# A change to a kernel

A Trainium2 kernel in Tile for eight cores. Each change is traced through the code before it is run; then its result is given, and at the end why.

## The inputs

From the reference program:

~~~python
kernel_name = 'mk_flamingo_gated_d1_seqx_r8_667950'
~~~

The reference program's inputs, by name, type and shape, before any split over the cores:

~~~text
x: bfloat16 [4, 256, 256]
ctx_512: bfloat16 [4, 256, 64]
g_xattn: bfloat16 [1]
g_ffn: bfloat16 [1]
L0_xattn_W_k: bfloat16 [64, 64]
L0_xattn_b_k: bfloat16 [64]
L0_xattn_ln_gamma: bfloat16 [256]
L0_xattn_ln_beta: bfloat16 [256]
L0_ffn_gate_w: bfloat16 [256, 8]
L0_ffn_gate_b: bfloat16 [8]
L0_ffn_w1: bfloat16 [8, 256, 1024]
L0_ffn_b1: bfloat16 [8, 1024]
L0_ffn_w2: bfloat16 [8, 1024, 256]
L0_ffn_b2: bfloat16 [8, 256]
~~~

## The kernel

This version passes the check below.

~~~python
from contextlib import ExitStack
import ml_dtypes
import numpy as np
from concourse import bass, mybir
from concourse.kernels.custom_comms.operand import get_peer_info
from concourse.libnrt import PhysicalAddress
from concourse.libnrt_rust import logical_to_physical_core_id
F32 = mybir.dt.float32
BF16 = mybir.dt.bfloat16
ACT = mybir.ActivationFunctionType
ALU = mybir.AluOpType
AX = mybir.AxisListType
ENG = mybir.EngineType
NB, S, D, F, E = 4, 256, 256, 1024, 8
LE = 4
NS = LE - 1
CAP = 100
P = 128
CA = 160
def input_shard_spec():
    return {
        "x": (("core_a", "core_b"), None, None),
        "ctx_512": (("core_a", "core_b"), None, None),
        "L0_ffn_w1": ("hbm", None, None),
        "L0_ffn_b1": ("hbm", None),
        "L0_ffn_w2": ("hbm", None, None),
        "L0_ffn_b2": ("hbm", None),
    }
def to_rank0(arm):
    rank0 = logical_to_physical_core_id(arm.logical - arm.logical % 8, arm.node_id_4)
    return get_peer_info(arm.pa, PhysicalAddress.from_phys(rank0, node_id=arm.node_id_4))
def kernel(tc, ins, outs):
    nc = tc.nc
    ins = {k: h[tuple(slice(None) for _ in h.shape)] for k, h in ins.items()}
    x_d, ctx_d = ins["x"], ins["ctx_512"]
    out = outs[0][:, :, :]
    v, a, g, pe, sp = nc.vector, nc.scalar, nc.gpsimd, nc.tensor, nc.sync
    ident_d = nc.inline_tensor(np.eye(P, dtype=ml_dtypes.bfloat16), name="ident_const")
    route_d = nc.inline_tensor(np.concatenate(
        [np.triu(np.ones((P, P))), np.tile(np.arange(1, S + 1), (P, 1))], axis=1).astype(ml_dtypes.bfloat16), name="route_const")
    with (
        tc.sbuf_pool(name="const", bufs=1) as cp,
        tc.sbuf_pool(name="work", bufs=2) as wp,
        tc.psum_pool(name="ps", bufs=7) as psa,
        tc.psum_pool(name="pw", bufs=1) as psw,
        tc.manual_schedule(engines={ENG.PE, ENG.Activation, ENG.DVE, ENG.SP, ENG.Pool}),
        ExitStack() as stack,
    ):
        x_sb = cp.tile([P, 2, D], BF16, name="x_sb")
        ctx_sb = cp.tile([P, 2, 64], BF16, name="ctx_sb")
        wk_sb = cp.tile([P, 64], BF16, name="wk_sb")
        ident = cp.tile([P, P], BF16, name="ident")
        gam = cp.tile([64, 256], BF16, name="gam")
        bet = cp.tile([P, 256], BF16, name="bet")
        gg = cp.tile([P, 2], BF16, name="gg")
        b1r = cp.tile([32, P], BF16, name="b1r")
        b2 = cp.tile([P, LE, D], BF16, name="b2")
        gw = cp.tile([P, 2, E], BF16, name="gw")
        gb = cp.tile([P, E], BF16, name="gb")
        route = cp.tile([P, P + S], BF16, name="route")
        tri, iota = route[:, 0:P], route[:, P:P + S]
        w1 = [cp.tile([P, 2, F], BF16, name=f"w1_{e}") for e in range(LE)]
        w2 = [cp.tile([P, 8, D], BF16, name=f"w2_{e}") for e in range(LE)]
        sp.dma_start(out=ctx_sb[:], in_=ctx_d[0].rearrange("(t p) d -> p t d", p=P))
        sp.dma_start(out=ident[:], in_=ident_d[:, :])
        sp.dma_start(out=x_sb[:, 0, :], in_=x_d[0, 0:P, :])
        sp.dma_start(out=x_sb[:, 1, :], in_=x_d[0, P:S, :])
        sp.dma_start(out=gg[:, 0:1], in_=ins["g_xattn"].unsqueeze(0).broadcast_to([P, 1]))
        sp.dma_start(out=bet[:], in_=ins["L0_xattn_ln_beta"].unsqueeze(0).broadcast_to([P, 256]))
        sp.dma_start(out=gw[:], in_=ins["L0_ffn_gate_w"].rearrange("(k p) e -> p k e", p=P))
        def load_w1(e):
            sp.dma_start(out=w1[e][:], in_=ins["L0_ffn_w1"][e].rearrange("(k p) f -> p k f", p=P))
        def load_w2(e, c0=0, c1=8):
            sp.dma_start(out=w2[e][:, c0:c1, :], in_=ins["L0_ffn_w2"][e, c0 * P:c1 * P, :].rearrange("(c p) d -> p c d", p=P))
        load_w1(0)
        sp.dma_start(out=b1r[:], in_=ins["L0_ffn_b1"].rearrange("e (c p) -> (e c) p", p=P))
        sp.dma_start(out=gb[:], in_=ins["L0_ffn_gate_b"].unsqueeze(0).broadcast_to([P, E]))
        sp.dma_start(out=route[:], in_=route_d[:, :])
        load_w2(0)
        for e in range(1, LE):
            load_w1(e)
        for e in range(1, LE):
            if e == LE - 1:
                load_w2(e, 0, 4)
                load_w2(e, 4, 8)
            else:
                load_w2(e)
            if e == 1:
                sp.dma_start(out=b2[:], in_=ins["L0_ffn_b2"].unsqueeze(0).broadcast_to([P, LE, D]))
        g.dma_start(out=wk_sb[0:64, :], in_=ins["L0_xattn_W_k"])
        g.dma_start(out=gam[:], in_=ins["L0_xattn_ln_gamma"].unsqueeze(0).broadcast_to([64, 256]))
        g.dma_start(out=gg[:, 1:2], in_=ins["g_ffn"].unsqueeze(0).broadcast_to([P, 1]))
        near, far = range(1, 4), range(4, 8)
        pieces = [(far, 0, 0, P), (near, 0, 0, D), (far, 0, P, D - P),
                  (near, 1, 0, CA), (far, 1, 0, CA), (near, 1, CA, D - CA), (far, 1, CA, D - CA)]
        every = [cp.tile([P, len(ranks), n], BF16, name=f"every{i}") for i, (ranks, t, c0, n) in enumerate(pieces)]
        fin = [cp.tile([P, 4, D], BF16, name=f"fin{t}") for t in range(2)]
        a.preload_act_table_set("natural_log_exp_and_others")
        negj = cp.tile([P, 256], BF16, name="negj")
        v.memset(negj[:], -1.0 / 256)
        ones = cp.tile([P, P], BF16, name="ones")
        v.memset(ones[:], 1.0)
        cT, gram, tt, ttg, oT0, oT1 = (cp.tile([P, n], BF16, name=name) for name, n in (
            ("cT", 256), ("gram", 64), ("tt", 256), ("ttg", 256), ("oT0", P), ("oT1", P)))
        oT = [oT0, oT1]
        for x in (wk_sb, gram, cT, oT0, tt, ttg, oT1):
            v.memset(x[64:P, :], 0.0)
        first_e = (v.partition_id() % 2) * LE
        pid = nc.partition_id([ENG.Activation, ENG.DVE, ENG.SP])
        warm_ps = psw.tile([P, 2, 256], F32, name="warm_ps", tag="w")
        def warm(n, m=2):
            for _ in range(n):
                pe.matmul(warm_ps[:, 0:m, :], negj[:, 0:P], negj[:].unsqueeze(1).broadcast_to([P, m, 256]), start=True, stop=True)
        warm(4)
        m_ps = psa.tile([64, 1], F32, name="m_ps", tag="a")
        for k in range(2):
            pe.matmul(m_ps[:], ctx_sb[:, k, :], negj[:, 0:1], start=k == 0, stop=k == 1)
        ctxm_ps = psa.tile([P, 64], F32, name="ctxm_ps", tag="a")
        for k in range(2):
            pe.matmul(ctxm_ps[:], negj[:, 0:P], ctx_sb[:, k, :], start=k == 0, stop=k == 1)
        cT_ps = psa.tile([64, 256], F32, name="cT_ps", tag="a")
        for k in range(2):
            pe.matmul(cT_ps[:, k * P:(k + 1) * P], ctx_sb[:, k, :], ident[:], start=True, stop=True)
        g_ps = psa.tile([64, 64], F32, name="g_ps", tag="a")
        pe.matmul(g_ps[:], wk_sb[:], wk_sb[:], start=True, stop=True)
        mneg = cp.tile([64, 1], F32, name="mneg")
        v.tensor_copy(mneg[:], m_ps[:])
        ctxc = cp.tile([P, 2, 64], BF16, name="ctxc")
        v.tensor_tensor(ctxc[:], ctx_sb[:], ctxm_ps[:].unsqueeze(1).broadcast_to([P, 2, 64]), ALU.add)
        a.activation(cT[0:64, :], cT_ps[:], ACT.Identity, bias=mneg[:])
        v.tensor_copy(gram[0:64, :], g_ps[:])
        xT_ps, xT, o_ps, z_ps, zg_ps = [], [], [], [], []
        for t in range(2):
            xT_ps.append(psa.tile([P, 2, P], BF16, name=f"xT_ps{t}", tag="a"))
            xT.append(cp.tile([P, 2, P], BF16, name=f"xT{t}"))
        mv = cp.tile([P, 2, 2], F32, name="mv")
        st = cp.tile([P, 2, 6], F32, name="st")
        epx = cp.tile([P, 2], F32, name="epx")
        def x_transposes(t):
            for jt in range(2):
                pe.transpose(xT_ps[t][:, jt, :], x_sb[:, t, jt * P:(jt + 1) * P], ident[:])
        def eps_keys(t):
            v.bn_aggr(mv[:, t, :], st[:, t, :])
            v.tensor_scalar(epx[:, t:t + 1], mv[:, t, 1:2], 1e-5, 256e-6, ALU.add, ALU.mult)
        def o_mm(t):
            o_ps.append(psa.tile([64, P], F32, name=f"o_ps{t}", tag="a"))
            for jt in range(2):
                pe.matmul(o_ps[t][:], ctxc[:, jt, :], xT[t][:, jt, :], start=jt == 0, stop=jt == 1)
        def z_mm(t):
            z_ps.append(psa.tile([P, 256], F32, name=f"z_ps{t}", tag="a"))
            pe.matmul(z_ps[t][:], oT[t][:], tt[:], start=True, stop=True)
        def zg_mm(t):
            zg_ps.append(psa.tile([P, 256], F32, name=f"zg_ps{t}", tag="a"))
            pe.matmul(zg_ps[t][:], oT[t][:], ttg[:], start=True, stop=True)
        t_ps = [psa.tile([64, 256], F32, name=f"t_ps{i}", tag="a") for i in range(2)]
        tg = cp.tile([P, 2], F32, name="tg")
        tg0 = cp.tile([P, 2], F32, name="tg0")
        hf = cp.tile([P, 1], F32, name="hf")
        tgn = cp.tile([P, 1], F32, name="tgn")
        nm1 = cp.tile([P, 2], F32, name="nm1")
        hm1 = cp.tile([P, 2], F32, name="hm1")
        x_transposes(0)
        v.tensor_copy(xT[0][:], xT_ps[0][:])
        x_transposes(1)
        a.copy(xT[1][:], xT_ps[1][:])
        pe.matmul(t_ps[0][:], gram[:], cT[:], start=True, stop=True)
        v.bn_stats(st[:, 0, :], x_sb[:, 0, :])
        a.copy(tt[0:64, :], t_ps[0][:])
        o_mm(0)
        v.tensor_copy(oT[0][0:64, :], o_ps[0][:])
        pe.matmul(t_ps[1][:], gram[:], cT[:], start=True, stop=True)
        o_mm(1)
        z_mm(0)
        v.tensor_tensor(ttg[0:64, :], t_ps[1][:], gam[:], ALU.mult)
        a.copy(oT[1][0:64, :], o_ps[1][:])
        a.activation(tg0[:], gg[:], ACT.Exp, scale=2.0)
        eps_keys(0)
        zg_mm(0)
        z_mm(1)
        zg_mm(1)
        v.bn_stats(st[:, 1, :], x_sb[:, 1, :])
        g.tensor_scalar(tg0[:], tg0[:], 1.0, None, ALU.add)
        v.reciprocal(tg0[:], tg0[:])
        eps_keys(1)
        l_ps = psa.tile([P, 5, E], F32, name="l_ps", tag="a")
        for t in range(2):
            for k in range(2):
                pe.matmul(l_ps[:, t, :], xT[t][:, k, :], gw[:, k, :], start=k == 0, stop=k == 1)
        for k in range(2):
            pe.matmul(l_ps[:, 4, :], ones[:], gw[:, k, :], start=k == 0, stop=k == 1)
        warm(1)
        b1_ps = psa.tile([P, 32], BF16, name="b1_ps", tag="a")
        pe.transpose(b1_ps[:], b1r[:], ident[:32, :32])
        b1 = cp.tile([P, 32], F32, name="b1")
        def col(name):
            return [cp.tile([P, 1], F32, name=f"{name}{t}") for t in range(2)]
        def wide(name, dt=F32):
            return [cp.tile([P, 256], dt, name=f"{name}{t}") for t in range(2)]
        sz, rs, nmx, sm, s1, r1 = (col(n) for n in ("sz", "rs", "nmx", "sm", "s1", "r1"))
        u, ex, xc, x1c, xh, h = wide("u"), wide("ex", BF16), wide("xc"), wide("x1c", BF16), wide("xh"), wide("h", BF16)
        junk = cp.tile([P, 256], F32, name="junk")
        junkv = cp.tile([P, 256], F32, name="junkv")
        xe = col("xe")
        xx = cp.tile([P, 2], F32, name="xx")
        tgs = cp.tile([P, 1], F32, name="tgs")
        def key_norm(t):
            a.activation(junk[:], z_ps[t][:], ACT.Square, accum_out=sz[t][:])
            a.activation(rs[t][:], sz[t][:], ACT.Ln, scale=1.0 / 256, bias=epx[:, t:t + 1])
            a.activation(rs[t][:], rs[t][:], ACT.Exp, scale=-0.5)
        def logits(t):
            v.scalar_tensor_tensor(u[t][:], zg_ps[t][:], rs[t][:], bet[:], ALU.mult, ALU.add)
            if t == 0:
                v.tensor_scalar(tgs[:], tgn[:], tgn[:], 1e-5, ALU.mult, ALU.add)
            else:
                v.tensor_scalar(xx[:], mv[:, :, 1], tgs[:], None, ALU.add)
            v.tensor_reduce(nmx[t][:], u[t][:], AX.X, ALU.max, negate=True)
        def softmax_exp(t):
            a.activation(ex[t][:], u[t][:], ACT.Exp, bias=nmx[t][:], accum_out=sm[t][:])
        dg = cp.tile([P, P], BF16, name="dg")
        def residual(t):
            v.scalar_tensor_tensor(x1c[t][:], ex[t][:], sm[t][:], xc[t][:], ALU.mult, ALU.add)
        def mean_squares(t):
            a.activation(junk[:], ex[t][:], ACT.Square, scale=1.0 / 16, accum_out=s1[t][:])
        def sum_reciprocal(t):
            v.reciprocal(sm[t][:], sm[t][:])
        def cross(t):
            v.scalar_tensor_tensor(junkv[:], ex[t][:], 2.0 / 256, xc[t][:], ALU.mult, ALU.mult, accum_out=xe[t][:])
        def factor(t):
            v.tensor_scalar(sm[t][:], sm[t][:], tg[:, 0:1], None, ALU.mult)
        def moment(t):
            v.tensor_scalar(s1[t][:], s1[t][:], sm[t][:], xe[t][:], ALU.mult, ALU.add)
        def norm2(t):
            a.activation(r1[t][:], s1[t][:], ACT.Ln, scale=sm[t][:], bias=xx[:, t:t + 1])
            a.activation(r1[t][:], r1[t][:], ACT.Exp, scale=-0.5)
        g.tensor_scalar(tg[:], tg0[:], -2.0, 1.0, ALU.mult, ALU.add)
        g.tensor_scalar(tgn[:], tg[:, 0:1], 1.0 / 256, None, ALU.mult)
        g.tensor_scalar(nm1[:], mv[:, :, 0], tgn[:], -1.0, ALU.add, ALU.mult)
        g.tensor_scalar(xc[0][:], x_sb[:, 0, :], nm1[:, 0:1], None, ALU.add)
        g.tensor_scalar(xc[1][:], x_sb[:, 1, :], nm1[:, 1:2], None, ALU.add)
        g.tensor_scalar(hf[:], tg[:, 1:2], 0.5, None, ALU.mult)
        g.tensor_scalar(hm1[:], nm1[:], -0.5, None, ALU.mult)
        for e in every[:2]:
            g.memset(e[:], 0.0)
        key_norm(0)
        logits(0)
        key_norm(1)
        lx = cp.tile([P, 2, E], F32, name="lx")
        a.copy(lx[:], l_ps[:, 0:2, :])
        softmax_exp(0)
        a.copy(b1[:], b1_ps[:])
        logits(1)
        mean_squares(0)
        sum_reciprocal(0)
        cross(0)
        factor(0)
        softmax_exp(1)
        mean_squares(1)
        moment(0)
        norm2(0)
        sum_reciprocal(1)
        cross(1)
        factor(1)
        residual(0)
        exT, exT_ps = [], []
        for t in range(2):
            exT.append(cp.tile([P, 2, P], BF16, name=f"exT{t}"))
            exT_ps.append(psa.tile([P, 2, P], BF16, name=f"exT_ps{t}", tag="a"))
        def ex_transposes(t):
            for k in range(2):
                pe.transpose(exT_ps[t][:, k, :], ex[t][:, k * P:(k + 1) * P], ident[:])
            a.copy(exT[t][:], exT_ps[t][:])
        def ex_logits(t):
            for k in range(2):
                pe.matmul(l_ps[:, 2 + t, :], exT[t][:, k, :], gw[:, k, :], start=k == 0, stop=k == 1)
        ex_transposes(0)
        warm(2)
        ex_transposes(1)
        warm(2)
        warm(1, 1)
        hT = cp.tile([P, 2, S], BF16, name="hT")
        def h_transposes(t):
            if t == 0:
                for k, copy in enumerate((v.tensor_copy, a.copy)):
                    hT_ps = psa.tile([P, P], F32, name="hT_ps0", tag="a")
                    pe.matmul(hT_ps[:], x1c[0][:, k * P:(k + 1) * P], dg[:], start=True, stop=True)
                    copy(hT[:, k, 0:P], hT_ps[:])
                for i in range(2):
                    ex_logits(i)
                warm(1)
            else:
                hT_ps = psa.tile([P, 2, P], BF16, name="hT_ps1", tag="a")
                for k in range(2):
                    pe.transpose(hT_ps[:, k, :], h[t][:, k * P:(k + 1) * P], ident[:])
                v.tensor_copy(hT[:, :, P:S], hT_ps[:])
        acc, b2c = wide("acc"), wide("b2c")
        y = wide("y", BF16)
        hid = [cp.tile([P, 8, S], BF16, name=f"hid{e}") for e in range(1)]
        def up_mm(ph, e, ft, t0, n):
            for k in range(2):
                pe.matmul(ph, w1[e][:, k, ft * P:(ft + 1) * P], hT[:, k, t0:t0 + n], start=k == 0, stop=k == 1)
        def down_mm(po, t, fts, c0=0, n=D):
            for ft in fts:
                pe.matmul(po[:], hid[0][:, ft, t * P:(t + 1) * P], w2[0][:, ft, c0:c0 + n], start=ft == 0, stop=ft == 7)
        v.tensor_scalar(dg[:], ident[:], r1[0][:], None, ALU.mult)
        moment(1)
        residual(1)
        a.activation(r1[1][:], s1[1][:], ACT.Ln, scale=sm[1][:], bias=xx[:, 1:2])
        h_transposes(0)
        a.activation(r1[1][:], r1[1][:], ACT.Exp, scale=-0.5)
        a.preload_act_table_set("gelu_apprx_tanh_and_others")
        for e in every[2:]:
            g.memset(e[:], 0.0)
        cc = stack.enter_context(tc.collective(
            replica_groups=[list(range(8))], shared_outs=[e[:] for e in every], sems=len(pieces)))
        lg = cp.tile([P, 2, E], F32, name="lg")
        for t in range(2):
            v.scalar_tensor_tensor(lg[:, t, :], l_ps[:, 4, :], nm1[:, t:t + 1], lx[:, t, :], ALU.mult, ALU.add)
        v.tensor_scalar(h[1][:], x1c[1][:], r1[1][:], None, ALU.mult)
        for t in range(2):
            v.scalar_tensor_tensor(lg[:, t, :], l_ps[:, 2 + t, :], sm[t][:], lg[:, t, :], ALU.mult, ALU.add)
        for t in range(2):
            v.scalar_tensor_tensor(lg[:, t, :], lg[:, t, :], r1[t][:], gb[:], ALU.mult, ALU.add)
        ph0 = [[psa.tile([P, 4, P], F32, name="ph", tag="a"), psa.tile([P, 4, P], F32, name="ph", tag="a")],
               [psa.tile([P, 4, P], F32, name="ph", tag="a"), psw.tile([P, 4, P], F32, name="ph", tag="w")]]
        def up0(t, ft):
            up_mm(ph0[t][ft // 4][:, ft % 4, :], 0, ft, t * P, P)
        def gelu0(t, ft):
            a.activation(hid[0][:, ft, t * P:(t + 1) * P], ph0[t][ft // 4][:, ft % 4, :], ACT.Gelu_apprx_tanh, bias=b1[:, ft:ft + 1])
        for ft in range(8):
            up0(0, ft)
            if ft == 1:
                h_transposes(1)
                v.tensor_scalar(h[0][:], x1c[0][:], r1[0][:], None, ALU.mult)
        for ft in range(4):
            up0(1, ft)
        for t in range(2):
            g.tensor_scalar(xh[t][:], x1c[t][:], 0.5, hm1[:, t:t + 1], ALU.mult, ALU.add)
        mx = cp.tile([P, 2, 8], F32, name="mx")
        hs = cp.tile([P, 2], F32, name="hs")
        th = cp.tile([P, 2, E], F32, name="th")
        ge = cp.tile([P, 2, E], F32, name="ge")
        comb = cp.tile([P, 2, E], F32, name="comb")
        cl = cp.tile([P, 2, LE], F32, name="cl")
        for t in range(2):
            v.max(mx[:, t, :], lg[:, t, :])
        sel = cp.tile([P, 2, NS], BF16, name="sel")
        routed = cp.tile([P, 2, NS], F32, name="routed")
        place = cp.tile([P, 2, NS], F32, name="place")
        count = cp.tile([1, 1], mybir.dt.int32, name="count")
        v.tensor_tensor(sel[:], lg[:, :, bass.ds(first_e + 1, NS)], mx[:, :, 1:2].broadcast_to([P, 2, NS]), ALU.is_ge)
        v.tensor_tensor(hs[:], mx[:, :, 0], mx[:, :, 1], ALU.add)
        v.tensor_copy(routed[:], sel[:])
        v.scalar_tensor_tensor(th[:], hs[:].unsqueeze(2).broadcast_to([P, 2, E]), -0.5, lg[:], ALU.mult, ALU.add)
        v.tensor_tensor(ge[:], lg[:], mx[:, :, 1:2].broadcast_to([P, 2, E]), ALU.is_ge)
        for ft in range(5):
            gelu0(0, ft)
        a.activation(th[:], th[:], ACT.Tanh)
        for ft in range(5, 8):
            gelu0(0, ft)
        place_ps = psa.tile([P, 3, NS], F32, name="place_ps", tag="a")
        pe.matmul(place_ps[:, 0, :], tri, sel[:, 0, :], start=True, stop=True)
        pe.matmul(place_ps[:, 1, :], ones[:], sel[:, 0, :], start=True, stop=False)
        pe.matmul(place_ps[:, 1, :], tri, sel[:, 1, :], start=False, stop=True)
        pe.matmul(place_ps[:, 2, :], ones[:], sel[:, 0, :], start=True, stop=False)
        pe.matmul(place_ps[:, 2, :], ones[:], sel[:, 1, :], start=False, stop=True)
        for ft in range(4, 8):
            up0(1, ft)
        for ft in range(3):
            gelu0(1, ft)
        class Round:
            def __init__(self, first, n):
                self.n, self.late = n, first > 0
                self.copy = a.copy if self.late else v.tensor_copy
                self.iota = iota[:, first:first + n]
                self.parts = [(c, min(CAP, n - c)) for c in range(0, n, CAP)]
                np_ = len(self.parts)
                self.hot = cp.tile([P, NS, 2, n], BF16, name=f"hot{first}")
                self.hotw = cp.tile([P, NS, 2, n], BF16, name=f"hotw{first}")
                self.back = cp.tile([CAP, np_, NS, 2, P], BF16, name=f"back{first}")
                self.hd = cp.tile([P, NS, 2, n], BF16, name=f"hd{first}")
                self.hid = cp.tile([P, NS, 8, n], BF16, name=f"hid_{first}")
                self.y = cp.tile([CAP, np_, NS, D], BF16, name=f"y_{first}")
            def psum(self, shape, dt, name):
                return psw.tile(shape, dt, name=name, tag="w") if self.late else psa.tile(shape, dt, name=name, tag="a")
            def slots(self, j):
                for t in range(2):
                    (g if self.late else v).tensor_scalar(self.hot[:, j, t, :], self.iota, (place if self.late else place_ps)[:, t, j:j + 1],
                                    routed[:, t, j:j + 1], ALU.is_equal, ALU.mult)
            def dispatch(self, j):
                ps = self.psum([P, 2, self.n], F32, "hd_ps")
                for k in range(2):
                    for t in range(2):
                        pe.matmul(ps[:, k, :], h[t][:, k * P:(k + 1) * P], self.hot[:, j, t, :], start=t == 0, stop=t == 1)
                return ps
            def dispatched(self, j, ps):
                self.copy(self.hd[:, j, :, :], ps[:])
            def up(self, j):
                per = 512 // self.n
                cuts = [0, 1, 3, 8] if j == 0 and per >= 5 else [*range(0, 8, per), 8]
                for fts in map(range, cuts, cuts[1:]):
                    f0 = fts[0]
                    ph = self.psum([P, per, self.n], F32, "ph")
                    for ft in fts:
                        for k in range(2):
                            pe.matmul(ph[:, ft - f0, :], w1[1 + j][:, k, ft * P:(ft + 1) * P], self.hd[:, j, k, :],
                                      start=k == 0, stop=k == 1)
                    b = (1 + j) * 8 + f0
                    if not self.late and j == NS - 1:
                        n = len(fts)
                        v.tensor_tensor(ph[:, 0:n, :], ph[:, 0:n, :], b1[:, b:b + n].unsqueeze(2).broadcast_to([P, n, self.n]), ALU.add)
                        a.activation(self.hid[:, j, fts[0]:fts[-1] + 1, :], ph[:, 0:n, :], ACT.Gelu_apprx_tanh)
                        continue
                    for ft in fts:
                        b = (1 + j) * 8 + ft
                        a.activation(self.hid[:, j, ft, :], ph[:, ft - f0, :], ACT.Gelu_apprx_tanh, bias=b1[:, b:b + 1])
            def weights(self, j):
                for t in range(2):
                    (g if self.late else v).tensor_scalar(self.hotw[:, j, t, :], self.iota, place[:, t, j:j + 1],
                                    cl[:, t, 1 + j:2 + j], ALU.is_equal, ALU.mult)
            def transposes(self):
                for i, (c, m) in enumerate(self.parts):
                    ps = self.psum([m, NS, 2, P], BF16, "back_ps")
                    for j in range(NS):
                        for t in range(2):
                            pe.transpose(ps[:, j, t, :], self.hotw[:, j, t, c:c + m], ident[:])
                    self.copy(self.back[0:m, i, :, :, :], ps[:])
            def down_ps(self, w=D):
                return [self.psum([m, w], F32, "po") for c, m in self.parts]
            def down_mm(self, po, j, fts, c0=0, w=D):
                for (c, m), ps in zip(self.parts, po):
                    for ft in fts:
                        pe.matmul(ps[:], self.hid[:, j, ft, c:c + m], w2[1 + j][:, ft, c0:c0 + w], start=ft == 0, stop=ft == 7)
            def down_bias(self, po, j, c0=0, w=D):
                for i, ((c, m), ps) in enumerate(zip(self.parts, po)):
                    v.tensor_tensor(self.y[0:m, i, j, c0:c0 + w], ps[:], b2[0:m, 1 + j, c0:c0 + w], ALU.add)
            def down(self, j, c0=0, w=D):
                po = self.down_ps(w)
                self.down_mm(po, j, range(8), c0, w)
                self.down_bias(po, j, c0, w)
            def down_t(self, j):
                ps = self.psum([P, 2, self.n], F32, "po")
                for k in range(2):
                    for ft in range(8):
                        pe.matmul(ps[:, k, :], w2[1 + j][:, ft, k * P:(k + 1) * P], self.hid[:, j, ft, :], start=ft == 0, stop=ft == 7)
                yT = cp.tile([P, 2, self.n], BF16, name=f"yT{j}")
                v.tensor_copy(yT[:], ps[:])
                return yT
            def down_back(self, j, yT):
                ps = self.psum([self.n, 2, P], BF16, "po")
                for k in range(2):
                    pe.transpose(ps[:, k, :], yT[:, k, :], ident[:])
                v.tensor_tensor(self.y[0:self.n, 0, j, :], ps[:].rearrange("p k d -> p (k d)"), b2[0:self.n, 1 + j, :], ALU.add)
            def down_late(self, j):
                for i, (c, m) in enumerate(self.parts):
                    ps = self.psum([m, D], F32, "po")
                    for ft in range(8):
                        pe.matmul(ps[:], self.hid[:, j, ft, c:c + m], w2[1 + j][:, ft, :], start=ft == 0, stop=ft == 7)
                    a.copy(junk[0:m, :], ps[:])
                    g.tensor_tensor(self.y[0:m, i, j, :], junk[0:m, :], b2[0:m, 1 + j, :], ALU.add)
            def combine(self, into, js):
                t, c0, n, ps = into
                terms = [(i, m, j) for j in js for i, (c, m) in enumerate(self.parts)]
                for i, m, j in terms:
                    pe.matmul(ps[:], self.back[0:m, i, j, t, :], self.y[0:m, i, j, c0:c0 + n],
                              start=j == 0 and i == 0, stop=j == NS - 1 and i == len(self.parts) - 1)
        later = Round(CAP, S - CAP)
        first = Round(0, CAP)
        po0 = psa.tile([P, D], F32, name="po", tag="a")
        down_mm(po0, 0, range(2))
        first.slots(0)
        first.slots(1)
        ps = [first.dispatch(0)]
        down_mm(po0, 0, range(2, 4))
        ps.append(first.dispatch(1))
        down_mm(po0, 0, range(4, 6))
        first.dispatched(0, ps[0])
        v.tensor_scalar(th[:], th[:], 1.0, hf[:], ALU.add, ALU.mult)
        first.slots(2)
        v.tensor_tensor(comb[:], th[:], ge[:], ALU.mult)
        first.dispatched(1, ps[1])
        v.tensor_copy(cl[:], comb[:, :, bass.ds(first_e, LE)])
        v.tensor_copy(place[:], place_ps[:, 0:2, :])
        v.tensor_reduce(count[:], place_ps[0:1, 2, :], AX.X, ALU.max)
        first.up(0)
        down_mm(po0, 0, range(6, 8))
        ps.append(first.dispatch(2))
        v.tensor_scalar(acc[0][:], po0[:], cl[:, 0, 0:1], None, ALU.mult)
        first.dispatched(2, ps[2])
        for t in range(2):
            g.tensor_scalar(b2c[t][:], b2[:, 0, :], cl[:, t, 0:1], None, ALU.mult)
            g.tensor_tensor(xh[t][:], xh[t][:], b2c[t][:], ALU.add)
            if t == 0:
                g.tensor_tensor(acc[t][:], acc[t][:], xh[t][:], ALU.add)
        first.weights(0)
        for j in range(1, NS):
            if j == NS - 1:
                first.weights(j)
            first.up(j)
            if j < NS - 1:
                first.weights(j)
        for ft in range(3, 8):
            gelu0(1, ft)
        yT0 = first.down_t(0)
        first.transposes()
        yT1 = first.down_t(1)
        first.down_back(0, yT0)
        for c0 in (0, P):
            first.down(2, c0, P)
            if c0 == 0:
                first.down_back(1, yT1)
        def sum_ps(n):
            return psa.tile([P, n], F32, name="po", tag="a")
        sums = [(0, 0, P, sum_ps(P)), (0, P, P, sum_ps(P)), (1, 0, D, sum_ps(D))]
        def finish(t, c0, n, ps):
            dst, src = (y, acc) if t == 0 else (acc, xh)
            v.tensor_tensor(dst[t][:, c0:c0 + n], src[t][:, c0:c0 + n], ps[:], ALU.add)
        first.combine(sums[0], range(NS))
        finish(*sums[0])
        first.combine(sums[1], range(2))
        first.combine(sums[2], range(2))
        first.combine(sums[1], [2])
        finish(*sums[1])
        first.combine(sums[2], [2])
        finish(*sums[2])
        for c0, n in ((0, CA), (CA, D - CA)):
            po = sum_ps(n)
            down_mm(po, 1, range(8), c0, n)
            v.scalar_tensor_tensor(y[1][:, c0:c0 + n], po[:], cl[:, 1, 0:1], acc[1][:, c0:c0 + n], ALU.mult, ALU.add)
        most = nc.values_load(count[:], engines=[ENG.PE, ENG.Activation, ENG.Pool],
                              skip_runtime_bounds_check_because="the count is only compared")
        with tc.If(most > CAP):
            for j in range(NS):
                later.slots(j)
                later.dispatched(j, later.dispatch(j))
                later.weights(j)
            later.transposes()
            for j in range(NS):
                later.up(j)
                later.down_late(j)
            for t in range(2):
                ps = later.psum([P, D], F32, "po")
                later.combine((t, 0, D, ps), range(NS))
                a.copy(junk[:], ps[:])
                g.tensor_tensor(y[t][:], y[t][:], junk[:], ALU.add)
        for arm in tc.SwitchCoreId([ENG.Pool], n=256):
            rank = arm.logical % 8
            if rank == 0:
                cc.wait_entry_barrier(synchronizes=[e[:] for e in every])
                chip = [type(arm)(k, n=256) for k in range(256)]
                chip = [p for p in chip if p.node_id_4 == arm.node_id_4 and 0 <= p.logical - arm.logical < 8]
                for i, (ranks, t, c0, n) in enumerate(pieces):
                    peers = [p for p in chip if p.logical - arm.logical in ranks]
                    cc.wait_inc(cc.sems[i], sum(to_rank0(p).peer_dma_mask.bit_count() for p in peers), acquire=[every[i][:]])
            else:
                to = to_rank0(arm)
                for i, (ranks, t, c0, n) in enumerate(pieces):
                    if rank in ranks:
                        cc.remote_dma(every[i][:, rank - ranks[0], :], y[t][:, c0:c0 + n], remote_sem=cc.sems[i],
                                      pid=to.peer_pid, routing_id=to.peer_routing_id, dma_engine_mask=to.peer_dma_mask)
        with tc.If(pid == 0):
            for i, (ranks, t, c0, n) in enumerate(pieces):
                cols = slice(c0, c0 + n)
                if ranks is near:
                    v.tensor_tensor(fin[t][:, 0, cols], y[t][:, cols], every[i][:, 0, :], ALU.add)
                    v.tensor_tensor(fin[t][:, 1, cols], every[i][:, 1, :], every[i][:, 2, :], ALU.add)
                else:
                    ev = every[i][:].rearrange("p (b h) d -> p b h d", h=2)
                    v.tensor_tensor(fin[t][:, 2:4, cols], ev[:, :, 0, :], ev[:, :, 1, :], ALU.add)
                if c0 + n == D:
                    b = slice(0, 2) if ranks is near else slice(2, 4)
                    (a if ranks is near else sp).dma_start(out=out[b, t * P:(t + 1) * P, :].rearrange("b p d -> p b d"), in_=fin[t][:, b, :])
~~~

## The check

Each version is built for the chip and then run in the instruction-level simulator with its race detector on. The run must end, and the outputs must be finite and agree with the reference within bounds. A version can fail by a data race, a semaphore race, a deadlock, NaN or inf, wrong values, a read of memory that it has not written, or a refusal by the build. The simulator fills memory that was never written with NaN and refuses most reads of bytes that still belong to an earlier tile. Tile gives a tile its slot at its first write; tiles of one tag take their slots in the order in which the code first writes them, while other ready work may be reordered; a deadlock over slots is found when the kernel is built.

## Change 1, to the kernel above

~~~diff
--- before.py
+++ after.py
@@ -90,10 +90,16 @@
         g.dma_start(out=wk_sb[0:64, :], in_=ins["L0_xattn_W_k"])
         g.dma_start(out=gam[:], in_=ins["L0_xattn_ln_gamma"].unsqueeze(0).broadcast_to([64, 256]))
         g.dma_start(out=gg[:, 1:2], in_=ins["g_ffn"].unsqueeze(0).broadcast_to([P, 1]))
-        near, far = range(1, 4), range(4, 8)
+        near, far = range(4), range(4, 8)
         pieces = [(far, 0, 0, P), (near, 0, 0, D), (far, 0, P, D - P),
                   (near, 1, 0, CA), (far, 1, 0, CA), (near, 1, CA, D - CA), (far, 1, CA, D - CA)]
         every = [cp.tile([P, len(ranks), n], BF16, name=f"every{i}") for i, (ranks, t, c0, n) in enumerate(pieces)]
+        own = [[(c0, n, every[i][:, 0, :]) for i, (ranks, t, c0, n) in enumerate(pieces) if ranks is near and t == tt] for tt in range(2)]
+        arrive = [e[:, 1:, :] if ranks is near else e[:] for e, (ranks, t, c0, n) in zip(every, pieces)]
+        def y_cols(t, c0, n):
+            for o0, on, ap in own[t]:
+                if o0 <= c0 and c0 + n <= o0 + on:
+                    return ap[:, c0 - o0:c0 - o0 + n]
         fin = [cp.tile([P, 4, D], BF16, name=f"fin{t}") for t in range(2)]
         a.preload_act_table_set("natural_log_exp_and_others")
         negj = cp.tile([P, 256], BF16, name="negj")
@@ -293,7 +299,6 @@
                     pe.transpose(hT_ps[:, k, :], h[t][:, k * P:(k + 1) * P], ident[:])
                 v.tensor_copy(hT[:, :, P:S], hT_ps[:])
         acc, b2c = wide("acc"), wide("b2c")
-        y = wide("y", BF16)
         hid = [cp.tile([P, 8, S], BF16, name=f"hid{e}") for e in range(1)]
         def up_mm(ph, e, ft, t0, n):
             for k in range(2):
@@ -311,7 +316,7 @@
         for e in every[2:]:
             g.memset(e[:], 0.0)
         cc = stack.enter_context(tc.collective(
-            replica_groups=[list(range(8))], shared_outs=[e[:] for e in every], sems=len(pieces)))
+            replica_groups=[list(range(8))], shared_outs=arrive, sems=len(pieces)))
         lg = cp.tile([P, 2, E], F32, name="lg")
         for t in range(2):
             v.scalar_tensor_tensor(lg[:, t, :], l_ps[:, 4, :], nm1[:, t:t + 1], lx[:, t, :], ALU.mult, ALU.add)
@@ -512,8 +517,8 @@
             return psa.tile([P, n], F32, name="po", tag="a")
         sums = [(0, 0, P, sum_ps(P)), (0, P, P, sum_ps(P)), (1, 0, D, sum_ps(D))]
         def finish(t, c0, n, ps):
-            dst, src = (y, acc) if t == 0 else (acc, xh)
-            v.tensor_tensor(dst[t][:, c0:c0 + n], src[t][:, c0:c0 + n], ps[:], ALU.add)
+            dst, src = (y_cols(t, c0, n), acc) if t == 0 else (acc[t][:, c0:c0 + n], xh)
+            v.tensor_tensor(dst, src[t][:, c0:c0 + n], ps[:], ALU.add)
         first.combine(sums[0], range(NS))
         finish(*sums[0])
         first.combine(sums[1], range(2))
@@ -525,7 +530,7 @@
         for c0, n in ((0, CA), (CA, D - CA)):
             po = sum_ps(n)
             down_mm(po, 1, range(8), c0, n)
-            v.scalar_tensor_tensor(y[1][:, c0:c0 + n], po[:], cl[:, 1, 0:1], acc[1][:, c0:c0 + n], ALU.mult, ALU.add)
+            v.scalar_tensor_tensor(y_cols(1, c0, n), po[:], cl[:, 1, 0:1], acc[1][:, c0:c0 + n], ALU.mult, ALU.add)
         most = nc.values_load(count[:], engines=[ENG.PE, ENG.Activation, ENG.Pool],
                               skip_runtime_bounds_check_because="the count is only compared")
         with tc.If(most > CAP):
@@ -541,31 +546,28 @@
                 ps = later.psum([P, D], F32, "po")
                 later.combine((t, 0, D, ps), range(NS))
                 a.copy(junk[:], ps[:])
-                g.tensor_tensor(y[t][:], y[t][:], junk[:], ALU.add)
+                for c0, n, ap in own[t]:
+                    g.tensor_tensor(ap, ap, junk[:, c0:c0 + n], ALU.add)
         for arm in tc.SwitchCoreId([ENG.Pool], n=256):
             rank = arm.logical % 8
             if rank == 0:
-                cc.wait_entry_barrier(synchronizes=[e[:] for e in every])
+                cc.wait_entry_barrier(synchronizes=arrive)
                 chip = [type(arm)(k, n=256) for k in range(256)]
                 chip = [p for p in chip if p.node_id_4 == arm.node_id_4 and 0 <= p.logical - arm.logical < 8]
                 for i, (ranks, t, c0, n) in enumerate(pieces):
-                    peers = [p for p in chip if p.logical - arm.logical in ranks]
-                    cc.wait_inc(cc.sems[i], sum(to_rank0(p).peer_dma_mask.bit_count() for p in peers), acquire=[every[i][:]])
+                    peers = [p for p in chip if p.logical - arm.logical in ranks and p.logical != arm.logical]
+                    cc.wait_inc(cc.sems[i], sum(to_rank0(p).peer_dma_mask.bit_count() for p in peers), acquire=[arrive[i]])
             else:
                 to = to_rank0(arm)
                 for i, (ranks, t, c0, n) in enumerate(pieces):
                     if rank in ranks:
-                        cc.remote_dma(every[i][:, rank - ranks[0], :], y[t][:, c0:c0 + n], remote_sem=cc.sems[i],
+                        cc.remote_dma(every[i][:, rank - ranks[0], :], y_cols(t, c0, n), remote_sem=cc.sems[i],
                                       pid=to.peer_pid, routing_id=to.peer_routing_id, dma_engine_mask=to.peer_dma_mask)
         with tc.If(pid == 0):
             for i, (ranks, t, c0, n) in enumerate(pieces):
                 cols = slice(c0, c0 + n)
-                if ranks is near:
-                    v.tensor_tensor(fin[t][:, 0, cols], y[t][:, cols], every[i][:, 0, :], ALU.add)
-                    v.tensor_tensor(fin[t][:, 1, cols], every[i][:, 1, :], every[i][:, 2, :], ALU.add)
-                else:
-                    ev = every[i][:].rearrange("p (b h) d -> p b h d", h=2)
-                    v.tensor_tensor(fin[t][:, 2:4, cols], ev[:, :, 0, :], ev[:, :, 1, :], ALU.add)
+                ev = every[i][:].rearrange("p (b h) d -> p b h d", h=2)
+                b = slice(0, 2) if ranks is near else slice(2, 4)
+                v.tensor_tensor(fin[t][:, b, cols], ev[:, :, 0, :], ev[:, :, 1, :], ALU.add)
                 if c0 + n == D:
-                    b = slice(0, 2) if ranks is near else slice(2, 4)
                     (a if ranks is near else sp).dma_start(out=out[b, t * P:(t + 1) * P, :].rearrange("b p d -> p b d"), in_=fin[t][:, b, :])
~~~

### Trace

1. The hunks in order.
   - `near` becomes `range(4)`. `every[1]`, `every[3]` and `every[5]` grow from three slots to four.
   - New `own`, `arrive` and `y_cols` give views: slot 0 of the near buffers, the remaining slots, and a column range of slot 0.
   - `y = wide("y", BF16)` goes away.
   - `shared_outs` takes `arrive`.
   - `finish` and the last `scalar_tensor_tensor` write through `y_cols`.
   - The late block adds `junk` into each view in `own[t]`.
   - `wait_entry_barrier`, `wait_inc` and `acquire` take `arrive`; `peers` excludes the core itself.
   - `remote_dma` reads `y_cols`.
   - The final sums use one four-slot pairwise form for near and far.

2. Views. The near pieces are index 1 `(near, 0, 0, 256)`, index 3 `(near, 1, 0, 160)` and index 5 `(near, 1, 160, 96)`. So `own[0] = [(0, 256, every[1][:, 0, :])]`, and `own[1]` holds (0, 160) from `every[3]` and (160, 96) from `every[5]`. `ranks is near` tests identity, and `near` and `far` are distinct objects. Does any caller of `y_cols` fall through and get `None`? The calls are (0,0,128), (0,128,128), (0,0,256), (1,0,160) and (1,160,96). The first three lie inside 0..256. The fourth satisfies 0+160 <= 160. The fifth fails the first range, since 256 <= 160 is false, then meets 160 <= 160 and 256 <= 256. `finish(*sums[2])` has t=1 and n=256, which would straddle both views, but its destination is `acc[t][:, c0:c0 + n]` and the conditional never evaluates `y_cols` there. All five resolve.

3. Stale name. Is `y` still used anywhere? `finish`, the scalar multiply-add, the late add, the send and the final sums were its users, and each was rewritten. `self.y` belongs to `Round` and is separate. No reader of the old name remains.

4. The memsets. `for e in every[:2]: g.memset(e[:], 0.0)` zeroes all four slots of `every[1]`; `every[2:]` is zeroed just before `tc.collective`. Could a memset land after the result in slot 0 and erase it? The memsets stand earlier in the program than `finish`, and they overlap the bytes written, so Tile's WAW tracking makes the DVE write wait for Pool's memset. The order is a tracked dependency, not one of queues.

5. First writes to slot 0. For t=0, `finish(*sums[0])` writes columns 0..127 of `every[1][:, 0, :]` and `finish(*sums[1])` writes 128..255: all 256. For t=1 the two trips write 160 columns of `every[3]` and 96 of `every[5]`: again all 256. The operands are BF16 SBUF out, one F32 SBUF input and one PSUM input, so there is at most one PSUM tensor input, as the Trainium skill's PSUM page requires. The output starts on partition 0 and is element-aligned.

6. Late block. For t=0 there is one add of 256 columns; for t=1, `junk[:, 0:160]` into `every[3]` slot 0 and `junk[:, 160:256]` into `every[5]` slot 0. All operands are in SBUF, so Pool may run it. `a.copy(junk[:], ps[:])` precedes it, and the next trip's copy overwrites `junk` only after the first trip's read through the tracked WAR. Output and first input are identical views, not shifted ones, so the overlap hazard of a displaced in-place operation does not arise.

7. Remote writes. Does an incoming write hit the local result on rank 0? Ranks 1, 2 and 3 send to `every[i][:, rank - 0, :]`, slots 1, 2 and 3. For `every[1]` each slot is 512 bytes per partition: slot 0 is 0..511, the arrivals are 512..2047. Rank 4 writes slot 0 of a far buffer, rank 7 slot 3; those are other tiles. Rank 0 sends nothing. Hence early arrivals may coexist with the DVE write of slot 0, because no byte is common.

8. Readiness. Slot 0 lies outside `arrive`, so does rank 0's readiness still cover the memset of slots 1 to 3? The memset instruction covers those bytes and `e[:, 1:, :]` overlaps it, so a ready signal tied to `arrive` still depends on it. Destinations of all near senders fall inside `arrive[i]`; far destinations fall inside the whole `e[:]`. The body of `tc.collective` is not printed, so whether it takes a partial view is unknown; no printed line speaks against it.

9. Counts. `near` now contains 0, so a rank-0 increment would never come. The filter `p.logical != arm.logical` leaves logical distances 1, 2 and 3 for near and 4 to 7 for far: three and four terms of `bit_count()`. The senders satisfying `rank in ranks` in the `else` arm are the same 1..3 and 4..7. Each piece has its own `cc.sems[i]`, seven in all. Expectation and increments agree, and two pieces cannot fill each other's wait.

10. Source on the senders. Rank 5, piece 4 `(far, 1, 0, 160)`, reads `every[3][:, 0, :]` locally, written by DVE and perhaps by Pool under the `If`. Both are earlier tracked writes, so the DMA waits for them. On ranks 1 to 7 no remote core writes their `every`, so the source is untouched while it is read.

11. Final sums. For a near piece `b=0` adds slot 0 and slot 1, and `b=1` adds slots 2 and 3. The old form added own plus rank 1, and rank 2 plus rank 3: the same pairs. Far is unchanged. Does the DVE read wait for arrivals? `acquire=[arrive[i]]` covers slots 1 to 3, and the read of `every[i][:]` overlaps it; slot 0 depends on its local writers. Shapes: `fin[t][:, 0:2, cols]` and `ev[:, :, 0, :]` are both [128, 2, n], all in BF16 SBUF at partition 0. After piece 1 both `fin[0]` near rows are complete for the output DMA; for t=1 pieces 3 and 5 fill 160 and 96 columns before it.

12. Space. Removed: two BF16 tiles of 512 bytes per partition. Added: (256 + 160 + 96) * 2 = 1024 bytes. The net is zero.

13. Weighing. The riskiest new access is rank 0's DVE write into slot 0 of a buffer already open to peers; `rank - ranks[0]` with rank at least 1 keeps every arrival off those bytes. The counts close through the self-exclusion. The residue is how the collective handles partial views. A pass is forecast.

Verdict before the run: it passes the check (chance of passing: 85 in 100).

### Result

The version passed the check.

## Why change 1 passed

A near version deadlocked:

~~~text
concourse.bass_interp.DeadlockException: Deadlock detected!
 Core 0 deadlocked waiting for Sem116 (DVE_88), sem=92 is_ge 94 in instruction I-2000
 Core 0 deadlocked waiting for Sem116 (DVE_88), sem=92 is_ge 93 in instruction I-1998
~~~

From that version to this one:

~~~diff
--- before.py
+++ after.py
@@ -556,5 +556,5 @@
                 chip = [p for p in chip if p.node_id_4 == arm.node_id_4 and 0 <= p.logical - arm.logical < 8]
                 for i, (ranks, t, c0, n) in enumerate(pieces):
-                    peers = [p for p in chip if p.logical - arm.logical in ranks]
+                    peers = [p for p in chip if p.logical - arm.logical in ranks and p.logical != arm.logical]
                     cc.wait_inc(cc.sems[i], sum(to_rank0(p).peer_dma_mask.bit_count() for p in peers), acquire=[arrive[i]])
             else:
~~~

With `near = range(4)` slot 0 of the near buffers is core 0's own result, written locally, and no core sends to it: the `else` arm sends only where `rank` is not 0. The count announced on core 0 must therefore leave core 0 out. `and p.logical != arm.logical` does that, leaving distances 1, 2, 3 for near and 4 to 7 for far, the same ranks that pass `rank in ranks` as senders.

The near version lacked only that condition, so for near pieces 1, 3 and 5 it also counted `to_rank0(p)` for core 0 itself: four senders' bits announced against three senders. `cc.wait_inc` only declares the count; the later readers of `arrive[i]` wait for it, here the vector adds under `tc.If(pid == 0)`. For the near pieces that count is never reached, so those adds cannot start. The message shows core 0 stopped at `DVE_88`, 92 against 93 and 94, which fits instructions waiting for vector adds, probably the output DMAs; it does not name the blocked adds. The counts of the far pieces are unaffected, as `range(4, 8)` never held 0.

The rule comes from the code and the settled meaning of `cc.wait_inc`: the announced total must equal what the peers send.

The trace in hindsight. Step 9 decided it: "a rank-0 increment would never come", closed by the self-exclusion. Recounted, it holds: three and four peers, seven semaphores. Steps 2, 5 and 7 also recount correctly: five `y_cols` ranges, 160 + 96 = 256, slot 0 in bytes 0 to 511. Step 12's 1024 bytes against two 512-byte tiles is right. Step 8 left the body of `tc.collective` open; the pass settles that the build and simulator accept `e[:, 1:, :]` as a shared output. Behaviour on a chip is not run.

To carry over. When a core's own slot is folded into a buffer that peers fill, check that the range now including that core is filtered wherever arrivals are counted, and compare the count with the ranks that actually send.
